# A change to a kernel

A Trainium2 kernel in Tile for eight cores. Each change is traced through the code before it is run; then its result is given, and at the end why.

## The inputs

From the reference program:

~~~python
kernel_name = 'mk_macaron_d1_jaxref_r8_d56d55'
_drawn_inputs = setup_float32
def setup_float32(seed: int=0):
    np.random.seed(seed)
    _w = jnp.asarray
    def _L0_attn_setup():
        import jax, jax.numpy as jnp
        import numpy as np
        import math
        N_EMBD = 128
        N_HEAD = 16
        BLOCK_SIZE = 128
        B, T = (4, 128)
        key = jax.random.key(0)
        ks = jax.random.split(key, 7)
        C = N_EMBD
        return {'x': jax.random.normal(ks[0], (B, T, C), dtype=jnp.float32), 'Wqk': jax.random.normal(ks[1], (C, 2 * C), dtype=jnp.float32) * 0.02, 'bqk': jnp.zeros((2 * C,), dtype=jnp.float32), 'Wgate': jax.random.normal(ks[2], (C, N_HEAD), dtype=jnp.float32) * 0.02, 'bgate': jnp.zeros((N_HEAD,), dtype=jnp.float32), 'Wproj': jax.random.normal(ks[3], (C, C), dtype=jnp.float32) * 0.02, 'bproj': jnp.zeros((C,), dtype=jnp.float32)}
    _L0_attn_in = _L0_attn_setup()
    def _L0_ffn_setup():
        import jax, jax.numpy as jnp
        import numpy as np
        B, T, D, E = (4, 128, 128, 8)
        HD = 4 * D
        key = jax.random.key(0)
        k1, k2, k3, k4 = jax.random.split(key, 4)
        std = 0.5 * D ** (-0.5)
        bound = 3.0 ** 0.5 * std
        x = jax.random.normal(k1, (B, T, D), dtype=jnp.float32)
        router_w = jax.random.normal(k2, (E, D), dtype=jnp.float32) * 0.02
        expert_fc = jax.random.uniform(k3, (E, D, HD), dtype=jnp.float32, minval=-bound, maxval=bound)
        expert_proj = jax.random.normal(k4, (E, D, HD), dtype=jnp.float32) * 0.02
        return {'x': x, 'router_w': router_w, 'expert_fc': expert_fc, 'expert_proj': expert_proj}
    _L0_ffn_in = _L0_ffn_setup()
    _d = {'L0_attn_x': _L0_attn_in['x'], 'L0_attn_Wqk': _L0_attn_in['Wqk'], 'L0_attn_bqk': _L0_attn_in['bqk'], 'L0_attn_Wgate': _L0_attn_in['Wgate'], 'L0_attn_bgate': _L0_attn_in['bgate'], 'L0_attn_Wproj': _L0_attn_in['Wproj'], 'L0_attn_bproj': _L0_attn_in['bproj'], 'L0_ffn_router_w': _L0_ffn_in['router_w'], 'L0_ffn_expert_fc': _L0_ffn_in['expert_fc'], 'L0_ffn_expert_proj': _L0_ffn_in['expert_proj']}
    _x0 = _d['L0_attn_x']
    _d['L0_attn_x'] = jax.random.normal(jax.random.fold_in(jax.random.key(0), 1), (8, 512, 128), dtype=_x0.dtype)
    del _x0
    return _d
def setup_float32(seed=0):
    import zlib
    import numpy as np
    out = dict(_drawn_inputs(seed))
    spreads = {'L0_attn_bqk': (0.0, 0.8), 'L0_attn_bgate': (0.0, 0.8), 'L0_attn_bproj': (0.0, 0.1)}
    factors = {'L0_attn_Wqk': 8.0, 'L0_attn_Wgate': 8.0, 'L0_attn_Wproj': 8.0}
    for name, (base, spread) in spreads.items():
        noise = np.random.default_rng([zlib.crc32(name.encode()), seed]).standard_normal(out[name].shape)
        drawn = base * np.exp(spread * noise) if base else spread * noise
        out[name] = jnp.asarray(drawn.astype(out[name].dtype))
    for name, factor in factors.items():
        out[name] = (out[name] * factor).astype(out[name].dtype)
    return out
def setup_inputs():
    return {k: jnp.asarray(v).astype(jnp.bfloat16) for k, v in setup_float32(0).items()}
~~~

## The kernel

This version passes the check below. Lines that stand in the diff are not repeated here, as marked.

~~~python
import concourse.bass as bass
from concourse import mybir
from concourse.libnrt import PhysicalAddress, get_dma_mask_from_physical, logical_to_physical_core_id
BF = mybir.dt.bfloat16
F32 = mybir.dt.float32
F16 = mybir.dt.float16
I32 = mybir.dt.int32
ALU = mybir.AluOpType
ACT = mybir.ActivationFunctionType
AX = mybir.AxisListType
NEG = -1.0e30
P = 128
WIN = [128, 64, 32, 16, 8]
CAP = 128
def input_shard_spec():
    return {"L0_attn_x": (("core_a", "core_b", "hbm"), None, None)}
def kernel(tc, ins, outs):
    nc = tc.nc
    out = outs[0][:, :, :]
    ins = {k: a[tuple(slice(None) for _ in a.shape)] for k, a in ins.items()}
    x = ins["L0_attn_x"]
    E = mybir.EngineType
    with tc.sbuf_pool(name="const", bufs=1) as cp, tc.sbuf_pool(name="work", bufs=1) as wp, tc.tile_pool(
        name="psum", bufs=1, space=bass.MemoryType.PSUM
    ) as pp:
        def ct(shape, dt, name):
            return cp.tile(shape, dt, name=name)
        def psf(shape, name, dt=F32):
            return pp.tile(shape, dt, name=name, tag="b", bufs=2)
        def psd(shape, name, dt=F32):
            return pp.tile(shape, dt, name=name, tag="d", bufs=3)
        mm = nc.tensor.matmul
        act = nc.scalar.activation
        V, G = nc.vector, nc.gpsimd
        x_sb = ct([P, 4, P], BF, "x_sb")
        rw = ct([8, P], BF, "rw")
        fc = ct([P, 8, 512], BF, "fc")
        pj = ct([P, 8, 512], BF, "pj")
        wqk = ct([P, 256], BF, "wqk")
        wg = ct([P, 16], BF, "wg")
        wpr = ct([P, P], BF, "wpr")
        bt = ct([P, 400], BF, "bt")
        every = ct([P, 2, 8, 256], BF, "every")
        with tc.manual_schedule(engines={E.PE, E.DVE, E.Activation, E.Pool, E.SP}):
            nc.sync.dma_start(out=x_sb[:], in_=x.rearrange("o (p c) d -> p (o c) d", c=4))
            nc.scalar.dma_start(out=rw[:], in_=ins["L0_ffn_router_w"])
            nc.scalar.preload_act_table_set("natural_log_exp_and_others")
            for e in range(0, 8, 2):
                for w_, key in ((pj, "L0_ffn_expert_proj"), (fc, "L0_ffn_expert_fc")):
                    nc.sync.dma_start(out=w_[:, e : e + 2, :], in_=ins[key][e : e + 2].rearrange("e d h -> d e h"))
            G.memset(bt[:], 0.0)
            nc.sync.dma_start(out=wqk[:], in_=ins["L0_attn_Wqk"])
            nc.sync.dma_start(out=wg[:], in_=ins["L0_attn_Wgate"])
            nc.sync.dma_start(out=wpr[:], in_=ins["L0_attn_Wproj"])
            nc.sync.dma_start(out=bt[0:1, 0:256], in_=ins["L0_attn_bqk"].rearrange("(o n) -> o n", o=1))
            nc.sync.dma_start(out=bt[0:1, 256:272], in_=ins["L0_attn_bgate"].rearrange("(o n) -> o n", o=1))
            nc.sync.dma_start(out=bt[0:1, 272:400], in_=ins["L0_attn_bproj"].rearrange("(o n) -> o n", o=1))
            ones = ct([P, P], BF, "ones")
# ... lines 59 to 67 stand in the diff
            G.affine_select(
                out=ident[:], in_=ones[:], pattern=[[-1, P]], compare_op=ALU.is_equal, fill=0.0, base=0, channel_multiplier=1
            )
            U = ct([P, P], BF, "U")
            G.affine_select(
                out=U[:], in_=ones[:], pattern=[[1, P]], compare_op=ALU.is_gt, fill=0.0, base=0, channel_multiplier=-1
            )
            G.affine_select(
                out=U[:], in_=U[:], pattern=[[-1, P]], compare_op=ALU.not_equal, fill=-8192.0, base=0, channel_multiplier=1
# ... lines 77 to 82 stand in the diff
            iota = ct([P, 1024], F16, "iota")
            G.iota(iota[:], pattern=[[1, 1024]], base=0, channel_multiplier=0, allow_small_or_imprecise_dtypes=True)
            ident16 = ct([P, P], F16, "ident16")
# ... lines 86 to 152 stand in the diff
                pb = psf([P, 512], f"pb{n}")
                for c in range(4):
                    V.tensor_scalar(Pm[:, c, :], iota[:], scalar1=pos[:, c : c + 1], scalar2=None, op0=ALU.is_equal)
                    for g in range(2):
                        mm(xs_ps[g][:], lhsT=xc[:, c, :], rhs=Pm[:, c, g * 512 : (g + 1) * 512], start=(c == 0), stop=(c == 3))
                    if c == 1:
                        for k in range(4):
                            mm(
                                pb[:, k * P : (k + 1) * P],
                                lhsT=pos16[:, k : k + 1].to_broadcast([P, P]),
                                rhs=ident16[:],
# ... lines 164 to 190 stand in the diff
                        e = 2 * g + k
                        for hc in range(4):
                            mm(
                                hp[:, k, hc, :],
                                lhsT=fc[:, e, hc * P : (hc + 1) * P],
                                rhs=xs[:, e * P : (e + 1) * P],
# ... lines 197 to 255 stand in the diff
                def scatter(c, e):
                    mm(
                        ops[c // 2][:, c % 2, 0:P],
                        lhsT=PT[:, e, c * P : (c + 1) * P],
                        rhs=Y[:, e, :],
# ... lines 261 to 270 stand in the diff
                    for e in (4, 5):
                        scatter(c, e)
                for c in range(4):
                    for e in (6, 7):
                        scatter(c, e)
                return xo, lambda c: V.scalar_tensor_tensor(
                    xo[:, c, :], in0=ops[c // 2][:, c % 2, 0:P], scalar=s[:, c : c + 1], in1=xin[:, c, :], op0=ALU.mult, op1=ALU.add
                )
            K = {}
            def pool_consts(part):
                if part == 0:
                    zeros = ct([P, 258], BF, "zeros")
                    G.memset(zeros[:], 0.0)
                    K["zeros"] = zeros
                    K["mq"], K["mk"] = [], []
                    for h in range(5):
                        w = WIN[h]
                        a = ct([P, P + w + 2], BF, f"msk{h}")
                        G.affine_select(
                            out=a[:], in_=zeros[:, 0 : P + w + 2], pattern=[[1, P + w + 2]], compare_op=ALU.is_gt, fill=NEG, base=0, channel_multiplier=-1
                        )
                        G.affine_select(
                            out=a[:], in_=a[:], pattern=[[-1, P + w + 2]], compare_op=ALU.is_ge, fill=NEG, base=w, channel_multiplier=1
# ... lines 294 to 314 stand in the diff
                G.memset(K["eps"][:], 1e-5)
                K["kT"] = wp.tile([P, 516], BF, name="kT")
                G.memset(K["kT"][:, 0:4], 0.0)
                K["m4"] = ct([P, 4, 16], BF, "m4")
                G.affine_select(
                    out=K["m4"][:],
                    in_=zeros[:, 0:64].rearrange("p (o h) -> p o h", o=4),
                    pattern=[[-1, 4], [0, 16]],
                    compare_op=ALU.is_ge,
                    fill=NEG,
                    base=0,
                    channel_multiplier=1,
                )
                K["v"] = wp.tile([P, 4, 5, 9], BF, name="v")
                G.memset(K["v"][:], 1.0)
                K["pt"] = []
                for h in range(5):
                    t = wp.tile([P, 4, 256], BF, name=f"pt{h}")
                    if h:
                        G.memset(t[:, :, P + WIN[h] : 256], 0.0)
                    K["pt"].append(t)
            def pool_consts2():
                E4 = K["E4"] = ct([P, 4, P], BF, "E4")
                G.affine_select(
                    out=E4[:],
                    in_=ones512,
                    pattern=[[128, 4], [1, P]],
                    compare_op=ALU.is_ge,
                    fill=0.0,
                    base=0,
                    channel_multiplier=-8,
                )
                G.affine_select(
                    out=E4[:], in_=E4[:], pattern=[[-128, 4], [-1, P]], compare_op=ALU.is_ge, fill=0.0, base=7, channel_multiplier=8
                )
                wpl = K["wpl"] = ct([P, P], BF, "wpl")
                G.affine_select(
                    out=wpl[:], in_=wpr[:], pattern=[[0, P]], compare_op=ALU.is_ge, fill=0.0, base=-40, channel_multiplier=1
                )
                K["p4"] = wp.tile([P, 4, P], BF, name="p4")
                G.memset(K["p4"][:, :, 64:P], 0.0)
# ... lines 356 to 363 stand in the diff
            def bn(c):
                V.bn_stats(st[:, c, :], x2[:, c, :])
            def ag(c):
# ... lines 367 to 373 stand in the diff
            act(bc[:, 0:1], ps[:, 0:1], ACT.Copy, scale=isq)
            nc.scalar.copy(bc[:, 1:2], ps[:, 1:2])
            rs = wp.tile([P, 4], F32, name="rs")
# ... lines 377 to 387 stand in the diff
                ps = psf([P, 2, P], f"aT_ps{g}", BF)
                for c in range(2):
                    nc.tensor.transpose(ps[:, c, :], xn[:, 2 * g + c, :], ident[:])
                (V.tensor_copy if g else nc.scalar.copy)(xTv[:, 2 * g : 2 * g + 2], ps[:])
            warm(1)
            qT = wp.tile([P, 512], BF, name="qT")
            km = [wp.tile([P, 512], BF, name=f"km{h}") for h in range(5)]
            psk = psf([P, 512], "k_ps")
            psq = psf([P, 512], "q_ps")
            mm(psk[:], lhsT=wqk[:, P : 2 * P], rhs=xT[:], start=True, stop=True)
            mm(psq[:], lhsT=wqk[:, 0:P], rhs=xT[:], start=True, stop=True)
            warm(2)
            act(qT[:], psq[:], ACT.Identity, bias=bc[:, 0:1], scale=isq)
            V.tensor_scalar(km[0][:], psk[:], scalar1=bc[:, 1:2], scalar2=hm[:, 0:1], op0=ALU.add, op1=ALU.mult)
            V.tensor_scalar(kT[:, 4:516], psk[:], scalar1=bc[:, 1:2], scalar2=None, op0=ALU.add)
            def mask_k(h):
                V.tensor_scalar(km[h][:], kT[:, 4:516], scalar1=hm[:, h : h + 1], scalar2=None, op0=ALU.mult)
            pd = [wp.tile([P, 512], BF, name=f"pd{o}") for o in range(4)]
            def prod(eng, o):
                eng.tensor_tensor(pd[o][:], qT[:], kT[:, 4 - o : 516 - o], op=ALU.mult)
            mq, mk, negm_t, pts = K["mq"], K["mk"], K["negm"], K["pt"]
            ngm = wp.tile([P, 5, 4], BF, name="ngm")
            Sps = {}
            def scores(h):
                w = WIN[h]
                L = P + w
                ps = Sps[h] = psd([P, 4, 256], f"S{h}")
                mm(ps[:, 0, 0:w], lhsT=ident[:], rhs=negm_t[:, 0:w], start=True, stop=True)
                for c in range(4):
                    lo = w if c == 0 else 0
                    mm(ps[:, c, lo:L], lhsT=ident[:], rhs=mq[h][:, lo:L], start=True, stop=False)
                    mm(
                        ps[:, c, lo:L],
                        lhsT=qT[:, c * P : (c + 1) * P],
                        rhs=km[h][:, c * P - w + lo : (c + 1) * P],
                        start=False,
                        stop=True,
                    )
            def row_max(h):
                V.tensor_reduce(ngm[:, h, :], Sps[h][:, :, 0 : P + WIN[h]], axis=AX.X, op=ALU.max, negate=True)
            def probs(h):
                w = WIN[h]
                L = P + w
                ps = psd([P, 4, 256], f"T{h}")
                for j in range(4):
                    l = L if j < 3 else P
                    if j == 3:
                        mm(ps[:, j, P:L], lhsT=ident[:], rhs=negm_t[:, 0:w], start=True, stop=True)
                    mm(ps[:, j, 0:l], lhsT=ident[:], rhs=mk[h][:, 0:l], start=True, stop=False)
                    mm(ps[:, j, 0:l], lhsT=km[h][:, j * P : (j + 1) * P], rhs=qT[:, j * P : j * P + l], start=False, stop=False)
                    if j < 3:
                        mm(
                            ps[:, j, P:L],
                            lhsT=ngm[:, h, j + 1 : j + 2].to_broadcast([P, P]),
                            rhs=ident[:, 0:w],
                            start=False,
                            stop=False,
                        )
                    mm(ps[:, j, 0:P], lhsT=ngm[:, h, j : j + 1].to_broadcast([P, P]), rhs=ident[:], start=False, stop=True)
                act(pts[h][:, :, 0:L], ps[:, :, 0:L], ACT.Exp)
            def weigh(h):
                pt = pts[h]
                for c in range(4):
                    mm(O[:, c, h, :], lhsT=pt[:, c, 0:P], rhs=v[:, c, h, :], start=True, stop=(c == 0))
                    if c:
                        mm(O[:, c, h, :], lhsT=pt[:, c - 1, P:256], rhs=v[:, c - 1, h, :], start=False, stop=True)
            scores(0)
# ... lines 455 to 460 stand in the diff
                mm(vps[:, c, :], lhsT=r0[:], rhs=bt[:, P : P + 40], start=False, stop=True)
            nc.scalar.copy(
                v[:].rearrange("p c h d -> p (c h) d")[:, :, 0:8], vps[:].rearrange("p c (h d) -> p (c h) d", h=5)
            )
            gp = psf([P, 4, 16], "gp")
            for c in range(4):
                mm(gp[:, c, :], lhsT=xT[:, c * P : (c + 1) * P], rhs=wg[:], start=True, stop=False)
                mm(gp[:, c, :], lhsT=r0[:], rhs=bt[:, 256:272], start=False, stop=True)
            scores(1)
            row_max(0)
            prod(V, 0)
            mask_k(2)
            gm = wp.tile([P, 4], F32, name="gm")
            V.tensor_reduce(gm[:], gp[:], axis=AX.X, op=ALU.max)
            prod(V, 1)
            ge = wp.tile([P, 4, 16], F32, name="ge")
            V.tensor_tensor(ge[:], gp[:], gm[:].unsqueeze(2).to_broadcast([P, 4, 16]), op=ALU.subtract)
            act(ge[:], ge[:], ACT.Exp)
            probs(0)
            scores(2)
            s4 = psf([P, 4, 64], "s4")
            for o in range(4):
                for c in range(4):
                    reg = s4[:, o, c * 16 : (c + 1) * 16]
                    if c == 0:
                        mm(reg, lhsT=ident[:], rhs=K["m4"][:, o, :], start=True, stop=False)
                    mm(reg, lhsT=pd[o][:, c * P : (c + 1) * P], rhs=bones[:], start=(c > 0), stop=True)
            row_max(1)
            gs = wp.tile([P, 4], F32, name="gs")
            V.tensor_reduce(gs[:], ge[:], axis=AX.X, op=ALU.add)
            mask_k(3)
            V.reciprocal(gs[:], gs[:])
            m = wp.tile([P, 64], F32, name="m4x")
            V.tensor_reduce(m[:], s4[:].rearrange("p o k -> p k o"), axis=AX.X, op=ALU.max)
            V.tensor_tensor(ge[:], ge[:], gs[:].unsqueeze(2).to_broadcast([P, 4, 16]), op=ALU.mult)
            e4 = wp.tile([P, 4, 64], F32, name="e4")
            V.tensor_tensor(e4[:], s4[:], m[:].unsqueeze(1).to_broadcast([P, 4, 64]), op=ALU.subtract)
            act(e4[:], e4[:], ACT.Exp)
            O = psf([P, 4, 5, 9], "O")
            probs(1)
            weigh(0)
            scores(3)
            row_max(2)
            mask_k(4)
            sm = wp.tile([P, 64], F32, name="sm4")
            V.tensor_reduce(sm[:], e4[:].rearrange("p o k -> p k o"), axis=AX.X, op=ALU.add)
            act(sm[:], sm[:], ACT.Ln)
            act(sm[:], sm[:], ACT.Exp, scale=-1.0)
            probs(2)
            weigh(1)
            scores(4)
            row_max(3)
            V.tensor_tensor(sm[:], sm[:], ge[:].rearrange("p c h -> p (c h)"), op=ALU.mult)
            p4 = K["p4"]
            V.tensor_tensor(
                p4[:, :, 0:64].rearrange("p c (o h) -> p o c h", o=4),
                e4[:].rearrange("p o (c h) -> p o c h", c=4),
                sm[:].rearrange("p (c h) -> p c h", c=4).unsqueeze(1).to_broadcast([P, 4, 4, 16]),
# ... lines 519 to 550 stand in the diff
                on[:, :, 0:40].rearrange("p c (h d) -> p c h d", h=5),
                O[:, :, :, 0:8],
# ... lines 553 to 607 stand in the diff
~~~

## The check

Each version is built for the chip and then run in the instruction-level simulator with its race detector on. The run must end, and the outputs must be finite and agree with the reference within bounds. A version can fail by a data race, a semaphore race, a deadlock, NaN or inf, wrong values, a read of memory that it has not written, or a refusal by the build. The simulator fills memory that was never written with NaN and refuses most reads of bytes that still belong to an earlier tile. Tile gives a tile its slot at its first write; tiles of one tag take their slots in the order in which the code first writes them, while other ready work may be reordered; a deadlock over slots is found when the kernel is built.

## Change 1, to the kernel above

~~~diff
--- before.py
+++ after.py
@@ -59,9 +59,9 @@
             V.memset(ones[:], 1.0)
             ones512 = ones[:].unsqueeze(1).to_broadcast([P, 4, P])
             nwarm = [0]
-            def warm(n):
+            def warm(n, alloc=psd):
                 nwarm[0] += 1
-                t = psd([P, 4, P], f"warm{nwarm[0]}")
+                t = alloc([P, 4, P], f"warm{nwarm[0]}")
                 for _ in range(n):
                     mm(t[:], lhsT=ones[:], rhs=ones512, start=True, stop=True)
             ident = ct([P, P], BF, "ident")
@@ -77,6 +77,17 @@
             )
             cst = ct([P, 4, 8], BF, "cst")
             G.iota(cst[:], pattern=[[0, 4], [128, 8]], base=8192, channel_multiplier=0, allow_small_or_imprecise_dtypes=True)
+            ohp = []
+            for n in range(2):
+                t = ct([P, 7, 8], BF, f"ohp{n}")
+                V.memset(t[:, 0:3, :], 0.0)
+                ohp.append(t)
+            rwr = ct([P, 8], BF, "rwr")
+            cen = ct([P, P], BF, "cen")
+            G.memset(cen[:], -1.0)
+            G.affine_select(
+                out=cen[:], in_=cen[:], pattern=[[-1, P]], compare_op=ALU.not_equal, fill=float(P - 1), base=0, channel_multiplier=1
+            )
             rwT = ct([P, 2, 9], BF, "rwT")
             G.memset(rwT[:, 0, 8:9], -1.0 / P)
             G.memset(rwT[:, 1, 8:9], 0.0)
@@ -86,67 +97,77 @@
             G.tensor_copy(ident16[:], ident[:])
             iop = ct([P, 8], F32, "iop")
             G.iota(iop[:], pattern=[[128, 8]], base=0, channel_multiplier=1, allow_small_or_imprecise_dtypes=True)
-            ohp = []
-            for n in range(2):
-                t = ct([P, 7, 8], BF, f"ohp{n}")
-                V.memset(t[:, 0:3, :], 0.0)
-                ohp.append(t)
-            rwp = ct([P, P], BF, "rwp")
-            V.memset(rwp[:], 0.0)
-            rws = ct([8, 1], F32, "rws")
-            V.tensor_reduce(rws[:], rw[:], axis=AX.X, op=ALU.add)
-            V.tensor_scalar(rwp[0:8, :], rw[:], scalar1=float(P), scalar2=rws[:], op0=ALU.mult, op1=ALU.subtract)
-            rwf = ct([8, P], F32, "rwf")
-            V.tensor_scalar(rwf[:], rw[:], scalar1=float(P), scalar2=rws[:], op0=ALU.mult, op1=ALU.subtract)
-            V.tensor_tensor(rwp[32:40, :], rwf[:], rwp[0:8, :], op=ALU.subtract)
+            iop16 = ct([P, 8], F16, "iop16")
+            G.iota(iop16[:], pattern=[[128, 8]], base=0, channel_multiplier=1, allow_small_or_imprecise_dtypes=True)
             pT = ct([P, 8, 4, P], BF, "pT")
-            def prep_pT(g, eng):
-                ps = psd([P, 8, P], f"pT_ps{g}", BF)
+            def prep_pT(g, eng, alloc=psd):
+                ps = alloc([P, 8, P], f"pT_ps{g}", BF)
                 for k in range(8):
                     e, hc = 2 * g + k // 4, k % 4
                     nc.tensor.transpose(ps[:, k, :], pj[:, e, hc * P : (hc + 1) * P], ident[:])
-                dst = pT[:, 2 * g : 2 * g + 2].rearrange("p e c d -> p (e c) d")
-                (V.tensor_copy if eng is V else nc.scalar.copy)(dst, ps[:])
-            def ffn(xb, xin, n, odt, late, pool_work):
+                def evac():
+                    dst = pT[:, 2 * g : 2 * g + 2].rearrange("p e c d -> p (e c) d")
+                    (V.tensor_copy if eng is V else nc.scalar.copy)(dst, ps[:])
+                return evac
+            def ffn(xb, xin, n, odt, pool_work):
                 xT = wp.tile([P, 4, P], BF, name=f"fT{n}")
+                fps = []
                 for g in range(2):
                     ps = psf([P, 2, P], f"fT_ps{n}_{g}", BF)
+                    fps.append(ps)
                     for c in range(2):
                         nc.tensor.transpose(ps[:, c, :], xb[:, 2 * g + c, :], ident[:])
-                    (V.tensor_copy if g else nc.scalar.copy)(xT[:, 2 * g : 2 * g + 2], ps[:])
+                nc.scalar.copy(xT[:, 0:2], fps[0][:])
                 if n == 0:
-                    ps = psd([P, P], "rwT_ps", BF)
-                    nc.tensor.transpose(ps[:], rwp[:], ident[:])
-                    V.tensor_copy(rwT[:, :, 0:8], ps[:, 0:64].rearrange("p (a b) -> p a b", a=2)[:, :, 0:8])
+                    ps = psd([P, 8], "rwT_ps", BF)
+                    nc.tensor.transpose(ps[:], rw[:], ident[0:8, 0:8])
+                    V.tensor_copy(rwr[:], ps[:])
+                V.tensor_copy(xT[:, 2:4], fps[1][:])
+                if n == 0:
+                    ev = prep_pT(0, nc.scalar)
+                    ev()
+                    ps = psd([P, 8], "rwc_ps")
+                    mm(ps[:], lhsT=cen[:], rhs=rwr[:], start=True, stop=True)
+                    V.tensor_copy(rwT[:, 0, 0:8], ps[:])
+                    V.tensor_tensor(rwT[:, 1, 0:8], ps[:], rwT[:, 0, 0:8], op=ALU.subtract)
+                st = wp.tile([P, 4, 6], F32, name=f"st{n}")
+                mv = wp.tile([P, 4, 2], F32, name=f"mv{n}")
+                s = wp.tile([P, 4], F32, name=f"s{n}")
+                def bn(c):
+                    V.bn_stats(st[:, c, :], xb[:, c, :])
                 warm(1)
                 lg = psf([P, 4, 9], f"lg{n}")
                 for c in range(4):
                     for a in range(2):
                         mm(lg[:, c, :], lhsT=xT[:, c, :], rhs=rwT[:, a, :], start=(a == 0), stop=(a == 1))
-                if n == 0:
-                    prep_pT(0, nc.scalar)
-                else:
-                    warm(2)
+                warm(1)
+                bn(0)
                 mx = wp.tile([P, 4], F32, name=f"mx{n}")
                 V.tensor_reduce(mx[:], lg[:, :, 0:8], axis=AX.X, op=ALU.max)
                 oh = ohp[n][:, 3:7, :]
                 V.tensor_tensor(oh, lg[:, :, 0:8], mx[:].unsqueeze(2).to_broadcast([P, 4, 8]), op=ALU.is_ge)
                 nm = wp.tile([P, 4], F32, name=f"nm{n}")
                 V.tensor_copy(nm[:], lg[:, :, 8])
+                bn(1)
                 rk = psf([P, 4, 8], f"rk{n}")
                 mm(rk[:], lhsT=ident[:], rhs=cst[:], start=True, stop=False)
                 mm(rk[:], lhsT=U[:], rhs=oh, start=False, stop=False)
                 for c in range(3):
                     mm(rk[:], lhsT=ones[:], rhs=ohp[n][:, c : c + 4, :], start=False, stop=(c == 2))
-                warm(2)
                 pos = wp.tile([P, 4], F32, name=f"pos{n}")
                 V.tensor_reduce(pos[:], rk[:], axis=AX.X, op=ALU.min)
+                if n == 0:
+                    ev1 = prep_pT(1, nc.scalar, psf)
+                else:
+                    warm(2)
                 xc = wp.tile([P, 4, P], BF, name=f"xc{n}")
                 pos16 = wp.tile([P, 4], F16, name=f"pos16{n}")
                 for c in range(4):
                     act(xc[:, c, :], xb[:, c, :], ACT.Identity, bias=nm[:, c : c + 1])
                     if c == 1:
                         nc.scalar.copy(pos16[:], pos[:])
+                if n == 0:
+                    ev1()
                 pool_work(0)
                 Pm = wp.tile([P, 4, 1024], BF, name=f"Pm{n}")
                 xs_ps = [psd([P, 512], f"xsp{n}_{g}") for g in range(2)]
@@ -164,27 +185,30 @@
                                 start=True,
                                 stop=True,
                             )
+                        if n == 0:
+                            ev2 = prep_pT(2, V)
+                if n == 0:
+                    ev3 = prep_pT(3, V, psf)
+                    ev2()
+                    ev3()
                 posb = wp.tile([P, 512], F16, name=f"posb{n}")
                 nc.scalar.copy(posb[:], pb[:])
                 xs = wp.tile([P, 1024], BF, name=f"xs{n}")
                 nc.scalar.copy(xs[:, 0:512], xs_ps[0][:])
-                st = wp.tile([P, 4, 6], F32, name=f"st{n}")
-                mv = wp.tile([P, 4, 2], F32, name=f"mv{n}")
-                s = wp.tile([P, 4], F32, name=f"s{n}")
-                V.bn_stats(st[:, 0, :], xb[:, 0, :])
-                V.bn_stats(st[:, 1, :], xb[:, 1, :])
+                if n == 1:
+                    bn(2)
+                    bn(3)
                 V.tensor_copy(xs[:, 512:1024], xs_ps[1][:])
                 PT = wp.tile([P, 8, 512], BF, name=f"PT{n}")
-                def build_PT(eng, e):
-                    eng.tensor_scalar(
-                        PT[:, e, :], posb[:], scalar1=iop[:, e : e + 1], scalar2=1.0, op0=ALU.is_equal, op1=ALU.mult
-                    )
-                for e in range(6):
-                    build_PT(G, e)
+                for e in range(8):
+                    if e < 3:
+                        G.tensor_tensor(PT[:, e, :], posb[:], iop16[:, e : e + 1].to_broadcast([P, 512]), op=ALU.is_equal)
+                    else:
+                        V.tensor_scalar(PT[:, e, :], posb[:], scalar1=iop[:, e : e + 1], scalar2=None, op0=ALU.is_equal)
                 pool_work(1)
                 Y = wp.tile([P, 8, P], BF, name=f"Y{n}")
                 yps = [None, None]
-                hps, Hs = {}, {}
+                rls, Hs = {}, {}
                 def up(g):
                     hp = psd([P, 2, 4, P], f"hp{n}_{g}")
                     for k in range(2):
@@ -197,59 +221,43 @@
                                 start=True,
                                 stop=True,
                             )
-                    rl = wp.tile([P, 2, 4, P], BF, name=f"rl{n}", bufs=3)
+                    rl = wp.tile([P, 2, 4, P], BF, name=f"rl{n}_{g}")
                     H = wp.tile([P, 2, 4, P], BF, name=f"H{n}_{g}")
                     if g < 3:
                         act(rl[:], hp[:], ACT.Relu)
                     else:
                         for k in range(2):
                             act(rl[:, k], hp[:, k], ACT.Relu)
-                    hps[g], Hs[g] = rl, H
+                    rls[g], Hs[g] = rl, H
                 def square(g):
                     if g < 3:
-                        V.tensor_tensor(Hs[g][:], hps[g][:], hps[g][:], op=ALU.mult)
+                        V.tensor_tensor(Hs[g][:], rls[g][:], rls[g][:], op=ALU.mult)
                     else:
                         for k in range(2):
-                            V.tensor_tensor(Hs[g][:, k], hps[g][:, k], hps[g][:, k], op=ALU.mult)
+                            V.tensor_tensor(Hs[g][:, k], rls[g][:, k], rls[g][:, k], op=ALU.mult)
                 def down(e):
                     if e % 4 == 0:
                         yps[e // 4] = psf([P, 4, P], f"yp{n}_{e}")
                     yp = yps[e // 4]
                     for hc in range(4):
                         mm(yp[:, e % 4, :], lhsT=Hs[e // 2][:, e % 2, hc, :], rhs=pT[:, e, hc, :], start=(hc == 0), stop=(hc == 3))
+                for g in range(4):
+                    up(g)
+                square(0)
+                down(0), down(1)
                 if n == 0:
-                    up(0)
-                    prep_pT(1, V)
-                    up(1)
-                    square(0)
-                    down(0), down(1)
-                    prep_pT(2, V)
-                    up(2)
-                    square(1)
-                    down(2), down(3)
-                    prep_pT(3, V)
-                    up(3)
-                else:
-                    up(0)
-                    up(1)
-                    up(2)
-                    up(3)
-                    late()
-                    square(0)
-                    down(0), down(1)
-                    square(1)
-                    down(2), down(3)
-                build_PT(V, 6)
-                build_PT(V, 7)
-                V.bn_stats(st[:, 2, :], xb[:, 2, :])
-                V.bn_stats(st[:, 3, :], xb[:, 3, :])
+                    bn(2)
+                square(1)
+                down(2), down(3)
+                if n == 0:
+                    bn(3)
                 square(2)
                 down(4), down(5)
                 for c in range(4):
                     V.bn_aggr(mv[:, c, :], st[:, c, :])
                 nc.scalar.copy(Y[:, 0:4, :], yps[0][:])
+                V.tensor_scalar(s[:], mv[:, :, 1], scalar1=1e-5, scalar2=2.0, op0=ALU.add, op1=ALU.mult)
                 square(3)
-                V.tensor_scalar(s[:], mv[:, :, 1], scalar1=1e-5, scalar2=2.0, op0=ALU.add, op1=ALU.mult)
                 V.reciprocal(s[:], s[:])
                 ops = [psd([P, 2, 512], f"op{n}_{g}") for g in range(2)]
                 xo = wp.tile([P, 4, P], odt, name=f"xo{n}")
@@ -261,10 +269,11 @@
                         start=(e == 0),
                         stop=(e == 7),
                     )
+                down(6)
                 for c in range(4):
                     for e in range(4):
                         scatter(c, e)
-                down(6), down(7)
+                down(7)
                 nc.scalar.copy(Y[:, 4:6, :], yps[1][:, 0:2, :])
                 V.tensor_copy(Y[:, 6:8, :], yps[1][:, 2:4, :])
                 for c in range(4):
@@ -294,21 +303,21 @@
                         )
                         K["mq"].append(a[:, 0 : P + w])
                         K["mk"].append(a[:, 1 : P + w + 1])
+                    r0 = K["r0"] = ct([P, P], BF, "r0")
+                    G.affine_select(
+                        out=r0[:], in_=ones[:], pattern=[[0, P]], compare_op=ALU.is_equal, fill=0.0, base=0, channel_multiplier=1
+                    )
+                    bones = K["bones"] = ct([P, 16], BF, "bones")
+                    G.affine_select(
+                        out=bones[:], in_=ones[:, 0:16], pattern=[[-8, 16]], compare_op=ALU.is_ge, fill=0.0, base=0, channel_multiplier=1
+                    )
+                    G.affine_select(
+                        out=bones[:], in_=bones[:], pattern=[[8, 16]], compare_op=ALU.is_ge, fill=0.0, base=7, channel_multiplier=-1
+                    )
+                    K["hm"] = ct([P, 16], F32, "hm")
+                    G.tensor_copy(K["hm"][:], bones[:])
                     return
                 zeros = K["zeros"]
-                r0 = K["r0"] = ct([P, P], BF, "r0")
-                G.affine_select(
-                    out=r0[:], in_=ones[:], pattern=[[0, P]], compare_op=ALU.is_equal, fill=0.0, base=0, channel_multiplier=1
-                )
-                bones = K["bones"] = ct([P, 16], BF, "bones")
-                G.affine_select(
-                    out=bones[:], in_=ones[:, 0:16], pattern=[[-8, 16]], compare_op=ALU.is_ge, fill=0.0, base=0, channel_multiplier=1
-                )
-                G.affine_select(
-                    out=bones[:], in_=bones[:], pattern=[[8, 16]], compare_op=ALU.is_ge, fill=0.0, base=7, channel_multiplier=-1
-                )
-                K["hm"] = ct([P, 16], F32, "hm")
-                G.tensor_copy(K["hm"][:], bones[:])
                 K["negm"] = ct([P, P], BF, "negt")
                 G.memset(K["negm"][:], NEG)
                 K["eps"] = ct([P, 1], F32, "eps")
@@ -356,8 +365,9 @@
                 K["on"] = wp.tile([P, 4, P], BF, name="on")
                 G.memset(K["on"][:, :, 40:P], 0.0)
             warm(4)
-            x2, fin = ffn(x_sb, x_sb, 0, F32, lambda: None, pool_consts)
-            warm(6)
+            x2, fin = ffn(x_sb, x_sb, 0, F32, pool_consts)
+            pool_consts2()
+            warm(4, psf)
             isq = 1.0 / (8.0**0.5)
             st = wp.tile([P, 4, 6], F32, name="sta")
             mv = wp.tile([P, 4, 2], F32, name="mva")
@@ -367,7 +377,7 @@
                 V.bn_aggr(mv[:, c, :], st[:, c, :])
             fin(0), fin(1), bn(0), fin(2), bn(1), ag(0), fin(3), bn(2), ag(1), bn(3), ag(2), ag(3)
             r0, bones, hm, kT, v = K["r0"], K["bones"], K["hm"], K["kT"], K["v"]
-            ps = psf([P, 2], "bc_ps")
+            ps = psd([P, 2], "bc_ps")
             for i in range(2):
                 mm(ps[:, i : i + 1], lhsT=bt[:, i * P : (i + 1) * P], rhs=r0[:, 0:1], start=True, stop=True)
             bc = ct([P, 2], F32, "bc")
@@ -377,11 +387,14 @@
             act(rs[:], mv[:, :, 1], ACT.Ln, bias=K["eps"][:])
             act(rs[:], rs[:], ACT.Exp, scale=-0.5)
             xn = wp.tile([P, 4, P], BF, name="xn")
-            for c in range(4):
-                (V, G)[c // 2].tensor_scalar(
+            nb = wp.tile([P, 4], F32, name="nb")
+            V.scalar_tensor_tensor(nb[:], in0=mv[:, :, 0], scalar=-1.0, in1=rs[:], op0=ALU.mult, op1=ALU.mult)
+            for c in range(2):
+                V.tensor_scalar(
                     xn[:, c, :], x2[:, c, :], scalar1=mv[:, c, 0:1], scalar2=rs[:, c : c + 1], op0=ALU.subtract, op1=ALU.mult
                 )
-            pool_consts2()
+            for c in (2, 3):
+                act(xn[:, c, :], x2[:, c, :], ACT.Identity, scale=rs[:, c : c + 1], bias=nb[:, c : c + 1])
             xT = wp.tile([P, 512], BF, name="xTa")
             xTv = xT[:].rearrange("d (p c) -> d c p", c=4)
             for g in range(2):
@@ -455,6 +468,7 @@
             mask_k(1)
             prod(G, 2)
             prod(G, 3)
+            G.memset(every[:], 0.0)
             vps = psf([P, 4, 40], "v_ps")
             for c in range(4):
                 mm(vps[:, c, :], lhsT=xT[:, c * P : (c + 1) * P], rhs=wqk[:, P : P + 40], start=True, stop=False)
@@ -519,32 +533,39 @@
                 op=ALU.mult,
             )
             row_max(4)
-            probs(3)
             p4T = wp.tile([P, 512], BF, name="p4T")
             ps = psf([P, 512], "p4T_ps", BF)
             for c in range(4):
                 nc.tensor.transpose(ps[:, c * P : (c + 1) * P], p4[:, c, :], ident[:])
             nc.scalar.copy(p4T[:], ps[:])
+            probs(3)
             weigh(2)
-            probs(4)
             gk = [wp.tile([P, 512], BF, name=f"gk{o}") for o in range(4)]
             pks = []
-            for i in range(2):
+            def expand(i):
                 pk = psd([P, 2, 512], f"pe{i}")
                 pks.append(pk)
                 for k in range(2):
                     mm(pk[:, k, :], lhsT=K["E4"][:, 2 * i + k, :], rhs=p4T[:], start=True, stop=True)
-                if i == 0:
-                    weigh(3)
-            for o in range(2):
-                V.tensor_tensor(gk[o][:], pks[0][:, o, :], kT[:, 4 - o : 516 - o], op=ALU.mult)
-            gx = wp.tile([P, 2, 512], BF, name="gx")
-            nc.scalar.copy(gx[:], pks[1][:])
+            def strided(t, c):
+                return t[:].rearrange("d (p c) -> d c p", c=4)[:, c, :]
+            expand(0)
+            probs(4)
+            weigh(3)
+            expand(1)
+            for o in range(4):
+                V.tensor_tensor(gk[o][:], pks[o // 2][:, o % 2, :], kT[:, 4 - o : 516 - o], op=ALU.mult)
+            aps = [psd([P, 2, 512], f"ap{i}") for i in range(2)]
+            def acc(c, lhsT, rhs, start=False, stop=False):
+                mm(aps[c // 2][:, c % 2, 0:P], lhsT=lhsT, rhs=rhs, start=start, stop=stop)
             weigh(4)
+            for c in range(4):
+                acc(c, r0[:], bt[:, 272:400], start=True)
+            for o in range(4):
+                for c in range(4):
+                    acc(c, strided(gk[o], c), K["wpl"][:])
             ro = wp.tile([P, 4, 5], F32, name="ro")
             V.reciprocal(ro[:], O[:, :, :, 8])
-            for o in (2, 3):
-                (G if o == 3 else V).tensor_tensor(gk[o][:], gx[:, o - 2, :], kT[:, 4 - o : 516 - o], op=ALU.mult)
             V.tensor_tensor(ro[:], ro[:], ge[:, :, 0:5], op=ALU.mult)
             on = K["on"]
             V.tensor_tensor(
@@ -553,55 +574,49 @@
                 ro[:].unsqueeze(3).to_broadcast([P, 4, 5, 8]),
                 op=ALU.mult,
             )
-            def strided(t, c):
-                return t[:].rearrange("d (p c) -> d c p", c=4)[:, c, :]
-            ap_ = psd([P, 4, P], "ap0")
-            for c in range(4):
-                mm(ap_[:, c, :], lhsT=r0[:], rhs=bt[:, 272:400], start=True, stop=False)
-                for o in range(4):
-                    mm(ap_[:, c, :], lhsT=strided(gk[o], c), rhs=K["wpl"][:], start=False, stop=(o == 3))
             ps = psf([P, 512], "onT_ps", BF)
             for c in range(4):
                 nc.tensor.transpose(ps[:, c * P : (c + 1) * P], on[:, c, :], ident[:])
             onT = wp.tile([P, 512], BF, name="onT")
             nc.scalar.copy(onT[:], ps[:])
-            warm(1)
-            x2h = wp.tile([P, 4, P], F32, name="x2h")
-            V.tensor_tensor(x2h[:], x2[:], ap_[:], op=ALU.add)
+            warm(2)
             x3 = wp.tile([P, 4, P], F32, name="x3")
             xb3 = wp.tile([P, 4, P], BF, name="xb3")
-            ap1 = psd([P, 4, P], "ap1")
-            for c in range(4):
-                mm(ap1[:, c, :], lhsT=strided(onT, c), rhs=wpr[:], start=True, stop=True)
-                V.tensor_tensor(xb3[:, c, :], x2h[:, c, :], ap1[:, c, :], op=ALU.add)
-            def pool2(part):
-                if part == 1:
-                    G.memset(every[:], 0.0)
-            x4, fin = ffn(xb3, x3, 1, BF, lambda: V.tensor_tensor(x3[:], x2h[:], ap1[:], op=ALU.add), pool2)
+            apc = wp.tile([P, 4, P], F32, name="apc")
+            for c in range(4):
+                acc(c, strided(onT, c), wpr[:], stop=True)
+            for c in range(4):
+                V.tensor_tensor(xb3[:, c, :], x2[:, c, :], aps[c // 2][:, c % 2, 0:P], op=ALU.add)
+            for i in range(2):
+                nc.scalar.copy(apc[:, 2 * i : 2 * i + 2, :], aps[i][:, :, 0:P])
+            G.tensor_tensor(x3[:], x2[:], apc[:], op=ALU.add)
+            cce = tc.collective(replica_groups=[list(range(8))], shared_outs=[every[:]], sems=2)
+            cc = cce.__enter__()
+            x4, fin = ffn(xb3, x3, 1, BF, lambda part: None)
             for c in range(4):
                 fin(c)
         mine = x4[:].rearrange("p (a c) d -> p a (c d)", a=2)
-        with tc.collective(replica_groups=[list(range(8))], shared_outs=[every[:]], sems=2) as cc:
-            for arm in tc.SwitchCoreId([mybir.EngineType.Pool], n=512):
-                node = arm.node_id_4
-                rank = arm.logical % 8
-                base = arm.logical - rank
-                phys = [logical_to_physical_core_id(base + r, node, trn_type="TRN2") for r in range(8)]
-                masks = [get_dma_mask_from_physical(p, phys[0]) for p in phys]
-                dst = PhysicalAddress.from_phys(phys[0])
+        for arm in tc.SwitchCoreId([mybir.EngineType.Pool], n=512):
+            node = arm.node_id_4
+            rank = arm.logical % 8
+            base = arm.logical - rank
+            phys = [logical_to_physical_core_id(base + r, node, trn_type="TRN2") for r in range(8)]
+            masks = [get_dma_mask_from_physical(p, phys[0]) for p in phys]
+            dst = PhysicalAddress.from_phys(phys[0])
+            for a in range(2):
+                cc.remote_dma(
+                    every[:, a, rank, :],
+                    mine[:, a, :],
+                    remote_sem=cc.sems[a],
+                    pid=dst.pnc,
+                    routing_id=dst.rid,
+                    dma_engine_mask=masks[rank],
+                )
+            if rank == 0:
+                total = sum(bin(m).count("1") for m in masks)
                 for a in range(2):
-                    cc.remote_dma(
-                        every[:, a, rank, :],
-                        mine[:, a, :],
-                        remote_sem=cc.sems[a],
-                        pid=dst.pnc,
-                        routing_id=dst.rid,
-                        dma_engine_mask=masks[rank],
-                    )
-                if rank == 0:
-                    total = sum(bin(m).count("1") for m in masks)
-                    for a in range(2):
-                        cc.wait_inc(cc.sems[a], total, acquire=[every[:, a]])
+                    cc.wait_inc(cc.sems[a], total, acquire=[every[:, a]])
+        cce.__exit__(None, None, None)
         view = out.rearrange("b (p a c) d -> a p b (c d)", a=2, c=2)
         for a in range(2):
             nc.sync.dma_start(out=view[a], in_=every[:, a])
~~~

### Trace

1. Hunks in order.
- `warm` takes an allocator.
- `ohp` is moved up; `rwr`, `cen` and `iop16` are new; `rwp`, `rws` and `rwf` are gone.
- `prep_pT` returns its evacuation as a closure.
- `ffn`: router weights go through two psd tiles; pT1 and pT3 use tag "b", pT0 and pT2 tag "d"; bn calls move; PT comes from Pool for e<3 and V for e≥3; `rl` has one tile per g; all `up` calls run first; `down(6)` precedes the scatters.
- `r0`, `bones`, `hm` are built in part 0; `pool_consts2` runs earlier; `bc_ps` uses tag "d".
- xn chunks 2 and 3 move to ACT with `nb`.
- The `every` memset moves up.
- Attention tail: new order, and `aps` replaces `ap0`/`ap1`.
- The collective is opened by hand before the second ffn and closed after the switch.

2. Router weights. `nc.tensor.transpose(ps[:], rw[:], ident[0:8, 0:8])` turns [8,128] into [128,8], BF in and BF out. `cen` is -1 everywhere, with 127 where p-i is 0; both are exact in bf16. `mm(ps, lhsT=cen, rhs=rwr)` gives 128·rw[m] minus the row sum, the quantity that `rwp` and `rwf` held. The high part goes to `rwT[:, 0, 0:8]` and the residue to `rwT[:, 1, 0:8]`. Column 8 is still set by the two memsets. The subtract has one PSUM input and one SBUF input, so it is legal. Are all of `rwT`'s bytes written before the `lg` matmuls? 0:8 and 8:9 in both planes: yes.

3. PSUM size. Tag "b" has 2 slots; its largest tiles are [P,4,P] F32 and [P,8,P] BF, 2048 bytes each, one bank. Tag "d" has 3 slots of 4096 bytes, two banks. 2 + 6 = 8 banks, unchanged. pT through `psf` fits one bank.

4. Tag "b" in ffn 0, in first-write order: fT0, fT1, lg, rk, pT1, pb, pT3, yp0, yp4, warm.
- lg needs fT0 copied by ACT, rk needs fT1 copied by V; both copies precede the lg matmuls.
- pT1 needs lg read (`mx`, `oh`, `nm`), all issued on V earlier.
- pb needs rk read by `pos`; pT3 needs `ev1()`, on ACT after the xc activations, which wait for `xb`, `nm` and `pos`.
- yp0 needs `posb`, yp4 needs `ev3()`. Does `ev3()` on V wait for something behind it? It needs only pT3's transposes, which follow the xs matmuls on PE, and those need only Pm, earlier on V. No cycle.

5. Tag "d" in ffn 0. xsp0 and xsp1 are live and pT2 takes the third slot at c==1. hp0, hp1 and hp2 take slots released by the xs copies and `ev2()`; all those sit before `up` on their engines. hp3 waits for a Relu of hp0, issued on ACT inside `up(0)`. op0 and op1 wait for later Relus. `bc_ps` takes the third slot. The next `warm(1)` waits for the `fin` reads on V, which wait on scatters already issued on PE. This closes.

6. Accumulation. `down(6)` opens and closes its group in yps[1]'s bank before the scatters. Each scatter chunk c owns a bank (`[P, 2, 512]` F32, index c%2), so `start=(e == 0)` cannot clear a neighbour. The copies of `yps[1]` follow `down(7)` in the trace, so Tile makes them wait.

7. PT. Pool does `is_equal` of `posb` (F16) with `iop16` broadcast; 0..1023 is exact in F16. Both operands are in SBUF. e=0,1,2 on Pool and 3..7 on V cover all eight. Positions near 8192 would match nothing.

8. Norm statistics. n=0: bn(0), bn(1), then 2 and 3 between squares. n=1: 0, 1, then 2 and 3 before the copy of xs. `bn_aggr` follows in both.

9. `rl` goes from three slots per n to four tiles of 2048 bytes: 4 KiB more in total. The largest tiles (fc, pj, every, pT, two Pm, two PT) are 8 KiB each, 64 KiB in all, so the roughly 208 KiB limit is not near.

10. xn. `nb` = -mean·rs; Identity computes rs·x2 + nb, which is (x2-mean)·rs. `K["r0"]`, `bones` and `hm` are created in part 0 from `ones`. `K["p4"]`, `on`, `E4` and `wpl` come from `pool_consts2()`, called before any reader.

11. Tail, tag "d": S3, T2, S4, T3, pe0, T4, pe1, ap0, ap1, warm.
- T3 reuses S3 after `row_max(3)`; pe0 reuses T2 after its Exp; T4 reuses S4 after `row_max(4)`, which precedes on V.
- pe1 reuses T3 after its Exp; ACT issues the p4T copy first, and its transposes precede `probs(3)` on PE.
- ap0 reuses pe0 after gk0 and gk1, ap1 reuses T4 after its Exp. `warm(2)` reuses pe1 after gk2 and gk3.
Tag "b": p4T takes s4's slot, released by the `e4` subtract; O stays; onT takes p4T's. No cycle.

12. `aps` groups. Do four open groups damage one another? c=0..3 lie at aps[c//2] half c%2, four different banks. PSUM in the Trainium skill says a `first_mm` clears the whole 2 KiB bank and only that one. Each bank gets one start (bias), four gk products, then `strided(onT, c)` with stop. `warm(2)` writes a third slot.

13. Reads of `aps`: V for xb3 and ACT for `apc` touch the same banks. Two engines reading one bank would collide, but both name the same tile, and Tile serialises same-bank pairs of two engines. Only columns 0:P, all written, are read. `G.tensor_tensor(x3[:], x2[:], apc[:])` stays in SBUF, and x3 is read only by the last `fin`.

14. Collective. `G.memset(every[:], 0.0)` is traced well before `cce.__enter__()`, so shared bytes are initialised before peers may be told they are ready. No instruction in ffn 1 touches `every`. The remote DMAs, the waits with `acquire=[every[:, a]]`, then `__exit__` and the output DMAs keep their order. Is opening it inside `manual_schedule` and closing outside accepted? The printed lines do not show the builder's rule, and the Trainium skill does not say; this stays open.

15. Weighing: slots, accumulation groups, operands and first writes all close. The riskiest new access is a peer's early write into `every`, closed by the memset traced before `__enter__()`; the leftover risk is the build refusing the overlapping contexts. The forecast is that the version passes.

Verdict before the run: it passes the check (chance of passing: 77 in 100).

### Result

The version was refused by the build.

~~~text
AssertionError: tensor_tensor on nc.gpsimd: is_equal with in0 dt.float16, in1 dt.float16 and out dt.bfloat16 has no Pool-engine datapath: with a floating-point out the Pool engine runs only pow, or add, subtract and mult on floating-point inputs (neuron-cc: NCC_IBIR766 "the Pool engine only supports pow/add/subtract/mult for float TensorTensor", or NCC_IXCG966 / NCC_IXCG083 when in0 is a 32- or 64-bit integer); use nc.vector.tensor_tensor
~~~

## Trying a fix

The message names a `tensor_tensor` on `nc.gpsimd` with `is_equal`, both inputs float16 and a bfloat16 output. That is the new line for `e < 3`: `posb` and `iop16` are F16, `PT` is BF. With a floating-point output, Pool's `tensor_tensor` offers only pow, add, subtract and mult. Step 7 checked the values and the memory, not the operation. A repair that keeps slices 0 to 2 on Pool has to build them by a form that Pool accepts. The kernel before the change has one: `tensor_scalar` with the F32 scalar from `iop`, `is_equal`, then `mult` by 1.0, on these dtypes. It keeps the new split between Pool and V; `nc.vector.tensor_tensor` would give that up. `iop16` then has no reader and goes. The other printed `G.tensor_tensor` calls, in `prod` and for `x3`, use `mult` and `add`.

~~~diff
--- before.py
+++ after.py
@@ -98,6 +98,4 @@
             iop = ct([P, 8], F32, "iop")
             G.iota(iop[:], pattern=[[128, 8]], base=0, channel_multiplier=1, allow_small_or_imprecise_dtypes=True)
-            iop16 = ct([P, 8], F16, "iop16")
-            G.iota(iop16[:], pattern=[[128, 8]], base=0, channel_multiplier=1, allow_small_or_imprecise_dtypes=True)
             pT = ct([P, 8, 4, P], BF, "pT")
             def prep_pT(g, eng, alloc=psd):
@@ -203,5 +201,7 @@
                 for e in range(8):
                     if e < 3:
-                        G.tensor_tensor(PT[:, e, :], posb[:], iop16[:, e : e + 1].to_broadcast([P, 512]), op=ALU.is_equal)
+                        G.tensor_scalar(
+                            PT[:, e, :], posb[:], scalar1=iop[:, e : e + 1], scalar2=1.0, op0=ALU.is_equal, op1=ALU.mult
+                        )
                     else:
                         V.tensor_scalar(PT[:, e, :], posb[:], scalar1=iop[:, e : e + 1], scalar2=None, op0=ALU.is_equal)
~~~

The build accepted this `tensor_scalar` form on Pool in the passing kernel, with the same tiles and dtypes, and it gives the same zeros and ones, so the refusal should go. No slot or PSUM bank is added, and SBUF use falls slightly. The refusal came early in the build, so it may hide a later fault: the collective opened inside `manual_schedule` and closed outside it, or the reordered tags "b" and "d". That open question carries most of the risk. Chance of passing: 66 in 100.

The patched version passed the check.

The run confirms that the refusal is gone and that it hid no second fault that this check finds; the patched version was not run on a chip. The patch cures the fault: the comparison stays on Pool in a form that the build accepts, with no order added. It gives up only the two-tensor form and `iop16`; the split at `e < 3` stays. Removing `iop16` was not tested alone. The printed code shows no other place to mend.

## Why change 1 failed

A comparison is outside the operations that a Pool `tensor_tensor` may run when its output is floating-point. The rule comes from the builder's message. What protected these lines before the change was the instruction form: `build_PT(G, e)` also compared on Pool, but through `tensor_scalar`, which the build accepted.

On a chip. The build refuses this version, so no program exists and nothing reaches a chip.

The trace in hindsight. Step 7 went wrong: "Pool does `is_equal` of `posb` (F16) with `iop16` broadcast". It checked the memory, the F16 exactness and the coverage of e, but never whether Pool has a comparison in the two-tensor form. The change itself shows the accepted form being replaced, and the other printed Pool `tensor_tensor` calls use only `ALU.mult` and `ALU.add`; that contrast marked the place. Step 15's "operands and first writes all close" was therefore too wide.

Step 14 left open whether a collective may be opened inside `manual_schedule` and closed outside. The patched version keeps those lines and passes, so the build accepts them. The slot orders of steps 4, 5 and 11 are likewise kept, and the build found no deadlock in them. One clause of step 4 is false all the same: it says that the xs matmuls "need only Pm, earlier on V", but they also read `xc[:, c, :]`, which ACT writes. That omission is harmless, since ACT writes `xc` from `xb` and `nm`, before `ev1()`.

To carry over. When a change brings in a Pool `tensor_tensor`, whether new or in place of a Pool `tensor_scalar`, check the operation against the output and input dtypes: with a floating-point output the build admits only pow, or add, subtract and mult on floating-point inputs, and a comparison such as `is_equal` is refused.
